# Feed-forward phase: per-engine order of the batch pipeline (split, projection, normalisation, gating, expert mixing, up/down matmuls) rearranged on Vector, Scalar and Tensor engines

A Trainium2 kernel in raw Bass, reviewed for correctness before it was run.

## The reference

~~~python
import numpy as np
import jax
import jax.numpy as jnp
def _softmax(x, axis=-1):
    return jax.nn.softmax(x, axis=axis)
def _gelu(x):
    return jax.nn.gelu(x, approximate=True)
def _silu(x):
    return jax.nn.silu(x)
def _sigmoid(x):
    return jax.nn.sigmoid(x)
def _layernorm(x, axis=-1, eps=1e-05):
    m = jnp.mean(x, axis=axis, keepdims=True)
    v = jnp.var(x, axis=axis, keepdims=True)
    return (x - m) / jnp.sqrt(v + eps)
def _scatter_add(tgt, idx, src, axis=0):
    return tgt.at[idx].add(src)
def _segment_sum(src, seg, n):
    return jax.ops.segment_sum(src, seg, n)
kernel_name = 'mk_hybrid_d1_jaxref_r8_5f7747'
def setup_inputs(seed: int=0):
    np.random.seed(seed)
    _w = jnp.asarray
    def _L0_attn_a_setup():
        import jax, jax.numpy as jnp
        import numpy as np
        HEADS = 16
        PHI = (1.0 + np.sqrt(5.0)) / 2.0
        def phi_bias(L):
            pos = jnp.arange(L, dtype=jnp.float32) * PHI % 1.0
            dist = jnp.abs(pos[:, None] - pos[None, :])
            return jnp.log(jnp.exp(-dist) + 1e-08)
        key = jax.random.key(seed)
        k1, k2, k3, k4 = jax.random.split(key, 4)
        B, L, D = (2, 256, 128)
        x = jax.random.normal(k1, (B, L, D), dtype=jnp.float32)
        w_qkv = jax.random.normal(k2, (D, 3 * D), dtype=jnp.float32) * D ** (-0.5)
        w_proj = jax.random.normal(k3, (D, D), dtype=jnp.float32) * D ** (-0.5)
        b_proj = jax.random.normal(k4, (D,), dtype=jnp.float32) * 0.01
        return {'x': x, 'w_qkv': w_qkv, 'w_proj': w_proj, 'b_proj': b_proj}
    _L0_attn_a_in = _L0_attn_a_setup()
    def _L0_attn_b_setup():
        import jax, jax.numpy as jnp
        import numpy as np
        import math
        B, N, DIM, H, DH, NNULL = (2, 256, 128, 16, 64, 2)
        SCALE = 8.0
        LN_EPS = 1e-05
        def _alibi_slopes(heads):
            start = 2.0 ** (-2.0 ** (-(math.log2(heads) - 3)))
            return np.array([start * start ** i for i in range(heads)], dtype=np.float32)
        def _l2norm(t):
            n = jnp.sqrt(jnp.sum(t * t, axis=-1, keepdims=True))
            return t / jnp.maximum(n, 1e-12)
        key = jax.random.key(seed)
        ks = jax.random.split(key, 6)
        inner = H * DH
        return {'x': jax.random.normal(ks[0], (B, N, DIM), dtype=jnp.float32), 'norm_g': jnp.ones((DIM,), jnp.float32), 'norm_b': jnp.zeros((DIM,), jnp.float32), 'Wq': jax.random.normal(ks[1], (DIM, inner), jnp.float32) * 0.02, 'Wkv': jax.random.normal(ks[2], (DIM, 2 * inner), jnp.float32) * 0.02, 'q_scale': jnp.ones((DH,), jnp.float32), 'k_scale': jnp.ones((DH,), jnp.float32), 'null_kv': jax.random.normal(ks[3], (H, 2 * NNULL, DH), jnp.float32), 'Wout': jax.random.normal(ks[4], (inner, DIM), jnp.float32) * 0.02}
    _L0_attn_b_in = _L0_attn_b_setup()
    def _L0_ffn_setup():
        import jax, jax.numpy as jnp
        import numpy as np
        B, S, H, F, E = (8, 256, 128, 512, 8)
        INIT_LAMBDA = 0.2
        key = jax.random.key(seed)
        ks = jax.random.split(key, 12)
        std = 0.02
        return {'hidden_states': jax.random.normal(ks[0], (B, S, H), jnp.float32), 'gate_w1': jax.random.normal(ks[1], (H, H), jnp.float32) * 0.01, 'gate_b1': jnp.zeros((H,), jnp.float32), 'gate_w2': jax.random.normal(ks[2], (E, H), jnp.float32) * 0.01, 'gate_b2': jnp.full((E,), INIT_LAMBDA, jnp.float32), 'W1': jax.random.normal(ks[3], (F, H), jnp.float32) * std, 'b1': jax.random.normal(ks[4], (F,), jnp.float32) * std, 'W2': jax.random.normal(ks[5], (H, F), jnp.float32) * std, 'b2': jax.random.normal(ks[6], (H,), jnp.float32) * std, 'TW1': jax.random.normal(ks[7], (E, F, H), jnp.float32) * std, 'Tb1': jax.random.normal(ks[8], (E, F), jnp.float32) * std, 'TW2': jax.random.normal(ks[9], (E, H, F), jnp.float32) * std, 'Tb2': jax.random.normal(ks[10], (E, H), jnp.float32) * std}
    _L0_ffn_in = _L0_ffn_setup()
    _d = {'L0_attn_a_x': _L0_attn_a_in['x'], 'L0_attn_a_w_qkv': _L0_attn_a_in['w_qkv'], 'L0_attn_a_w_proj': _L0_attn_a_in['w_proj'], 'L0_attn_a_b_proj': _L0_attn_a_in['b_proj'], 'L0_attn_b_norm_g': _L0_attn_b_in['norm_g'], 'L0_attn_b_norm_b': _L0_attn_b_in['norm_b'], 'L0_attn_b_Wq': _L0_attn_b_in['Wq'], 'L0_attn_b_Wkv': _L0_attn_b_in['Wkv'], 'L0_attn_b_q_scale': _L0_attn_b_in['q_scale'], 'L0_attn_b_k_scale': _L0_attn_b_in['k_scale'], 'L0_attn_b_null_kv': _L0_attn_b_in['null_kv'], 'L0_attn_b_Wout': _L0_attn_b_in['Wout'], 'L0_ffn_gate_w1': _L0_ffn_in['gate_w1'], 'L0_ffn_gate_b1': _L0_ffn_in['gate_b1'], 'L0_ffn_gate_w2': _L0_ffn_in['gate_w2'], 'L0_ffn_gate_b2': _L0_ffn_in['gate_b2'], 'L0_ffn_W1': _L0_ffn_in['W1'], 'L0_ffn_b1': _L0_ffn_in['b1'], 'L0_ffn_W2': _L0_ffn_in['W2'], 'L0_ffn_b2': _L0_ffn_in['b2'], 'L0_ffn_TW1': _L0_ffn_in['TW1'], 'L0_ffn_Tb1': _L0_ffn_in['Tb1'], 'L0_ffn_TW2': _L0_ffn_in['TW2'], 'L0_ffn_Tb2': _L0_ffn_in['Tb2']}
    _x0 = _d['L0_attn_a_x']
    _d['L0_attn_a_x'] = jax.random.normal(jax.random.fold_in(jax.random.key(seed), 1), (4, 1024, 128), dtype=_x0.dtype)
    del _x0
    return _d
def reference(L0_attn_a_x, L0_attn_a_w_qkv, L0_attn_a_w_proj, L0_attn_a_b_proj, L0_attn_b_norm_g, L0_attn_b_norm_b, L0_attn_b_Wq, L0_attn_b_Wkv, L0_attn_b_q_scale, L0_attn_b_k_scale, L0_attn_b_null_kv, L0_attn_b_Wout, L0_ffn_gate_w1, L0_ffn_gate_b1, L0_ffn_gate_w2, L0_ffn_gate_b2, L0_ffn_W1, L0_ffn_b1, L0_ffn_W2, L0_ffn_b2, L0_ffn_TW1, L0_ffn_Tb1, L0_ffn_TW2, L0_ffn_Tb2):
    def _L0_attn_a_ref(x, w_qkv, w_proj, b_proj):
        import jax, jax.numpy as jnp
        import numpy as np
        HEADS = 16
        PHI = (1.0 + np.sqrt(5.0)) / 2.0
        def phi_bias(L):
            pos = jnp.arange(L, dtype=jnp.float32) * PHI % 1.0
            dist = jnp.abs(pos[:, None] - pos[None, :])
            return jnp.log(jnp.exp(-dist) + 1e-08)
        B, L, D = x.shape
        H = HEADS
        Dh = D // H
        scale = Dh ** (-0.5)
        qkv = (x @ w_qkv).reshape(B, L, 3, H, Dh)
        q = jnp.transpose(qkv[:, :, 0], (0, 2, 1, 3))
        k = jnp.transpose(qkv[:, :, 1], (0, 2, 1, 3))
        v = jnp.transpose(qkv[:, :, 2], (0, 2, 1, 3))
        attn = jnp.einsum('bhid,bhjd->bhij', q, k) * scale
        attn = attn + phi_bias(L)[None, None]
        attn = jax.nn.softmax(attn, axis=-1)
        out = jnp.einsum('bhij,bhjd->bhid', attn, v)
        out = jnp.transpose(out, (0, 2, 1, 3)).reshape(B, L, D)
        return out @ w_proj + b_proj
    def _L0_attn_b_ref(x, norm_g, norm_b, Wq, Wkv, q_scale, k_scale, null_kv, Wout):
        import jax, jax.numpy as jnp
        import numpy as np
        import math
        B, N, DIM, H, DH, NNULL = (2, 256, 128, 16, 64, 2)
        SCALE = 8.0
        LN_EPS = 1e-05
        def _alibi_slopes(heads):
            start = 2.0 ** (-2.0 ** (-(math.log2(heads) - 3)))
            return np.array([start * start ** i for i in range(heads)], dtype=np.float32)
        def _l2norm(t):
            n = jnp.sqrt(jnp.sum(t * t, axis=-1, keepdims=True))
            return t / jnp.maximum(n, 1e-12)
        b, n, dim = x.shape
        h, dh, nn = (H, DH, NNULL)
        j = n + nn
        mu = jnp.mean(x, axis=-1, keepdims=True)
        var = jnp.mean((x - mu) ** 2, axis=-1, keepdims=True)
        xn = (x - mu) * jax.lax.rsqrt(var + LN_EPS) * norm_g + norm_b
        q = (xn @ Wq).reshape(b, n, h, dh).transpose(0, 2, 1, 3)
        kv = x @ Wkv
        k, v = jnp.split(kv, 2, axis=-1)
        k = k.reshape(b, n, h, dh).transpose(0, 2, 1, 3)
        v = v.reshape(b, n, h, dh).transpose(0, 2, 1, 3)
        null = null_kv.reshape(h, nn, 2, dh)
        nk = jnp.broadcast_to(null[:, :, 0, :][None], (b, h, nn, dh))
        nv = jnp.broadcast_to(null[:, :, 1, :][None], (b, h, nn, dh))
        k = jnp.concatenate([nk, k], axis=2)
        v = jnp.concatenate([nv, v], axis=2)
        q = _l2norm(q) * q_scale
        k = _l2norm(k) * k_scale
        sim = jnp.einsum('bhid,bhjd->bhij', q, k) * SCALE
        irow = jnp.arange(j - n, j)
        jcol = jnp.arange(j)
        bias = -jnp.abs(jcol[None, :] - irow[:, None]).astype(sim.dtype)
        slopes = jnp.asarray(_alibi_slopes(h))[:, None, None]
        sim = sim + slopes * bias
        causal = jnp.triu(jnp.ones((n, j), dtype=bool), k=j - n + 1)
        neg = jnp.finfo(sim.dtype).max
        sim = jnp.where(causal[None, None], -neg, sim)
        attn = jax.nn.softmax(sim, axis=-1)
        out = jnp.einsum('bhij,bhjd->bhid', attn, v)
        out = out.transpose(0, 2, 1, 3).reshape(b, n, h * dh)
        return out @ Wout
    def _L0_ffn_ref(hidden_states, gate_w1, gate_b1, gate_w2, gate_b2, W1, b1, W2, b2, TW1, Tb1, TW2, Tb2):
        import jax, jax.numpy as jnp
        import numpy as np
        B, S, H, F, E = (8, 256, 128, 512, 8)
        INIT_LAMBDA = 0.2
        x = hidden_states
        h = jax.nn.relu(jnp.einsum('bsh,oh->bso', x, gate_w1) + gate_b1)
        g = jnp.einsum('bso,eo->bse', h, gate_w2) + gate_b2
        g = g.mean(axis=1)
        mW1 = W1 + jnp.einsum('be,efh->bfh', g, TW1)
        mb1 = b1 + g @ Tb1
        mW2 = W2 + jnp.einsum('be,ehf->bhf', g, TW2)
        mb2 = b2 + g @ Tb2
        u = jax.nn.gelu(jnp.einsum('bsh,bfh->bsf', x, mW1) + mb1[:, None, :])
        out = jnp.einsum('bsf,bhf->bsh', u, mW2) + mb2[:, None, :]
        return out
    x = L0_attn_a_x
    x = x + _L0_attn_a_ref(_layernorm(x, axis=-1), L0_attn_a_w_qkv, L0_attn_a_w_proj, L0_attn_a_b_proj)
    x = x + _L0_ffn_ref(_layernorm(x, axis=-1), L0_ffn_gate_w1, L0_ffn_gate_b1, L0_ffn_gate_w2, L0_ffn_gate_b2, L0_ffn_W1, L0_ffn_b1, L0_ffn_W2, L0_ffn_b2, L0_ffn_TW1, L0_ffn_Tb1, L0_ffn_TW2, L0_ffn_Tb2)
    x = x + _L0_attn_b_ref(_layernorm(x, axis=-1), L0_attn_b_norm_g, L0_attn_b_norm_b, L0_attn_b_Wq, L0_attn_b_Wkv, L0_attn_b_q_scale, L0_attn_b_k_scale, L0_attn_b_null_kv, L0_attn_b_Wout)
    x = x + _L0_ffn_ref(_layernorm(x, axis=-1), L0_ffn_gate_w1, L0_ffn_gate_b1, L0_ffn_gate_w2, L0_ffn_gate_b2, L0_ffn_W1, L0_ffn_b1, L0_ffn_W2, L0_ffn_b2, L0_ffn_TW1, L0_ffn_Tb1, L0_ffn_TW2, L0_ffn_Tb2)
    return x
_drawn_inputs = setup_inputs
def setup_inputs(seed=0):
    import zlib
    import numpy as np
    out = dict(_drawn_inputs(seed))
    spreads = {'L0_attn_b_norm_g': (1.0, 0.6),
     'L0_attn_b_norm_b': (0.0, 0.8),
     'L0_attn_b_q_scale': (1.0, 0.6),
     'L0_attn_b_k_scale': (1.0, 0.6),
     'L0_ffn_gate_b1': (0.0, 0.8),
     'L0_ffn_gate_b2': (0.20000000298023224, 0.6)}
    factors = {'L0_attn_a_b_proj': 5.557,
     'L0_ffn_gate_w1': 8.0,
     'L0_ffn_gate_w2': 8.0,
     'L0_ffn_b1': 5.135,
     'L0_ffn_Tb1': 8.0,
     'L0_ffn_Tb2': 2.726}
    for name, (base, spread) in spreads.items():
        noise = np.random.default_rng([zlib.crc32(name.encode()), seed]).standard_normal(out[name].shape)
        drawn = base * np.exp(spread * noise) if base else spread * noise
        out[name] = jnp.asarray(drawn.astype(out[name].dtype))
    for name, factor in factors.items():
        out[name] = (out[name] * factor).astype(out[name].dtype)
    return out
~~~

## The kernel before

This version passed the check below.

Parts that the change does not touch are left out, as marked.

~~~python
from contextlib import ExitStack
import concourse.bass as bass
from concourse import mybir
F32 = mybir.dt.float32
F16 = mybir.dt.float16
BF16 = mybir.dt.bfloat16
ALU = mybir.AluOpType
ACT = mybir.ActivationFunctionType
AX = mybir.AxisListType
ds = bass.ds
P = 128
B, L, D = 4, 1024, 128
NT = L // P
HA, DA = 16, 8
HB, DB = 16, 64
NNULL = 2
FF, NE = 512, 8
FB = FF // P
EPS = 1e-5
A_QK = 6 * DA
A_M = A_QK
A_POS = A_M + 3
A_KPOS = A_POS + 3 * NT
A_ROWS = A_KPOS + 3 * NT
A_SPLIT_Q = [0, 0, 0, 1, 1, 2]
A_SPLIT_K = [0, 1, 2, 0, 1, 0]
def project_a(nc, t, d):
    with ExitStack() as c:
        def sb(n, s, dt): return c.enter_context(nc.sbuf_tensor(n, s, dt))
        def ps(n, s, dt): return c.enter_context(nc.psum_tensor(n, s, dt))
        def sem(n): return c.enter_context(nc.semaphore(n))
# ... lines 32 to 45 left out
        psV = ps("pa_psV", [P, L], F32)
        loaded, weights = sem("pa_loaded"), sem("pa_weights")
        var_ready, std_ready, xn_ready, psT_ready = sem("pa_var"), sem("pa_std"), sem("pa_xn"), sem("pa_psT")
        xnT_ready, qk_ready, v_ready = sem("pa_xnT"), sem("pa_qk"), sem("pa_v")
# ... lines 50 to 54 left out
        def _(sp):
            sp.dma_start(x[:], d["x_sorted"].rearrange("b (t p) e -> p b t e", p=P)).then_inc(loaded, 16)
            sp.dma_start(wqkv[:], d["w_qkv"]).then_inc(weights, 16)
            sp.dma_start(t["identf"][:], d["identf"]).then_inc(weights, 16)
# ... lines 59 to 67 left out
        def _(dve):
            v = nc.vector
            v.memset(t["v_a"][:, :, :, DA:DA + 1], 1.0)
            dve.wait_ge(loaded, 16)
            n_step = 3 + 2 * 4
            with dve.Fori(0, B) as b:
# ... lines 74 to 148 left out
FFN_LOADS = {"gate": ("gw1", "gb1", "gw2", "gb2row", "gb2col", "tb2", "b2", "ones"),
             "up": ("w1", "tb1", "b1", "tw1"), "down": ("w2", "tw2")}
def ffn_tiles(nc, c, name, project):
    def sb(n, s, dt): return c.enter_context(nc.sbuf_tensor(f"{name}_{n}", s, dt))
    t = {"tw1": sb("tw1", [P, NE, FF], F32), "tw2": sb("tw2", [P, NE, FF], F32),
# ... lines 154 to 156 left out
         "tb2": sb("tb2", [NE, D], F32), "b2": sb("b2", [1, D], F32), "ones": sb("ones", [1, P], F32)}
    if project:
        t.update({"wproj": sb("wproj", [P, D], F32), "bproj": sb("bproj", [P, D], F32),
                  "perm": sb("perm", [P, NT, L], BF16)})
# ... lines 161 to 180 left out
def ffn(nc, t, d, to, name, project):
    with ExitStack() as c:
        def sb(n, s, dt): return c.enter_context(nc.sbuf_tensor(f"{name}_{n}", s, dt))
        def ps(n, s, dt): return c.enter_context(nc.psum_tensor(f"{name}_{n}", s, dt))
        opart = sb("opart", [P, 3, NT, P], BF16) if project else None
        orest = sb("orest", [P, NT, P], F32) if project else None
        oT = sb("oT", [P, L], F32) if project else None
        stats, mv = sb("stats", [P, NT, 6], F32), sb("mv", [P, NT, 2], F32)
        var, std, rstd = (sb(n, [P, NT], F32) for n in ("var", "std", "rstd"))
# ... lines 190 to 200 left out
        mb1 = [sb(f"mb1{i}", [P, FB], F32) for i in range(2)]
        mb2 = [sb(f"mb2{i}", [P, D], F32) for i in range(2)]
        u = sb("u", [P, 2, FB, 512], F32)
        psT = ps("psT", [P, L], F32)
        psG = ps("psG", [P, L], F32)
        psU = [ps(f"psU{i}", [P, 512], F32) for i in range(2)]
        psD = [ps(f"psD{i}", [P, 512], F32) for i in range(2)]
        s = {n: c.enter_context(nc.semaphore(f"{name}_{n}")) for n in (
            "opart oT_turned oT_copied projected x_in var_ready std_ready xn_ready xn_turned xnT_copied gated relu "
            "hwide g_summed gcol_summed g_ready gcol_ready mb2_summed mw1_ready mb1_ready mw2_ready mb2_ready "
            "up gelu down x_done step stored proj_loaded gate_loaded up_loaded down_loaded").split()}
        def loaded(engine, what):
            names = ("wproj", "bproj", "perm", "x", "x", "x", "x") if what == "proj" else FFN_LOADS[what]
            if what != "proj" or project:
                engine.wait_ge(s[what + "_loaded"], 16 * len(names))
        with nc.Block() as block:
            @block.vector
            def _(dve):
                v = nc.vector
                st = Steps(s["step"], 0)
                def run(ins):
                    dve.wait_ge(s["step"], st.after(ins))
                def x_of(b):
                    return t["x"][:, b, :, :]
                def split_out(b):
                    if b >= B:
                        return
                    o = t["o_a"][:, :, b * HA:(b + 1) * HA, :].rearrange("p t h e -> p t (h e)")
                    if b:
                        dve.wait_ge(s["oT_turned"], b)
                    run(v.tensor_copy(opart[:, 0, :, :], o))
                    run(v.tensor_tensor(orest[:], o, opart[:, 0, :, :], ALU.subtract))
                    run(v.tensor_copy(opart[:, 1, :, :], orest[:]))
                    v.tensor_tensor(opart[:, 2, :, :], orest[:], opart[:, 1, :, :], ALU.subtract).then_inc(s["opart"], 1)
                    loaded(dve, "proj")
                    run(v.tensor_tensor(x_of(b), x_of(b), t["bproj"][:].unsqueeze(1).broadcast_to([P, NT, D]), ALU.add))
                def normalize(b):
                    if project:
                        dve.wait_ge(s["projected"], b + 1)
                        v.tensor_tensor(x_of(b), x_of(b), psG[:].rearrange("p (t e) -> p t e", e=D), ALU.add)\
                         .then_inc(s["x_in"], 1)
                        dve.wait_ge(s["x_in"], b + 1)
                    for i in range(NT):
                        ins = v.bn_stats(stats[:, i, :], t["x"][:, b, i, :])
                    run(ins)
# ... lines 246 to 257 left out
                    dve.wait_ge(s["xn_ready"], b + 1)
                def gate(b):
                    dve.wait_ge(s["relu"], 2 * b + 2)
                    run(v.tensor_tensor(hmean[:], hsum[:, 0:1], hsum[:, 1:2], ALU.add))
                    v.tensor_scalar(hwide[:], hmean[:].broadcast_to([P, P]), 1.0 / L, None, ALU.mult)\
                     .then_inc(s["hwide"], 1)
                    dve.wait_ge(s["g_summed"], b + 1)
                    v.tensor_tensor(g[:], psG[:, 0:NE], t["gb2row"][:], ALU.add).then_inc(s["g_ready"], 1)
                    dve.wait_ge(s["g_ready"], b + 1)
                def mix(dst, src, base, ready):
                    for e in range(NE):
                        ins = v.scalar_tensor_tensor(out=dst[:], in0=src[:, e, :], scalar=g[:, e:e + 1],
                                                     in1=(base if e == 0 else dst)[:], op0=ALU.mult, op1=ALU.add)
                        if e < NE - 1:
                            run(ins)
                    ins.then_inc(ready, 1)
                def weights(b):
                    if b >= 2:
                        dve.wait_ge(s["down"], 2 * b - 2)
                    mix(mw1[b % 2], t["tw1"], t["w1"], s["mw1_ready"])
                    run(v.tensor_tensor(gb[:], t["tb1"][:], g[:].unsqueeze(1).broadcast_to([P, FB, NE]), ALU.mult))
                    run(v.tensor_reduce(mb1[b % 2][:], gb[:], AX.X, ALU.add))
                    v.tensor_tensor(mb1[b % 2][:], mb1[b % 2][:], t["b1"][:], ALU.add).then_inc(s["mb1_ready"], 1)
                    mix(mw2[b % 2], t["tw2"], t["w2"], s["mw2_ready"])
                    dve.wait_ge(s["mb2_summed"], b + 1)
                    v.tensor_copy(mb2[b % 2][:], psG[:, 0:D]).then_inc(s["mb2_ready"], 1)
                    dve.wait_ge(s["mb2_ready"], b + 1)
                    run(v.tensor_tensor(x_of(b), x_of(b), mb2[b % 2][:].unsqueeze(1).broadcast_to([P, NT, D]), ALU.add))
                def add_down(b, j):
                    xh = t["x"][:, b, j * 4:j * 4 + 4, :]
                    dve.wait_ge(s["down"], 2 * b + j + 1)
                    v.tensor_tensor(xh, xh, psD[j][:].rearrange("p (t e) -> p t e", e=D), ALU.add).then_inc(s["x_done"], 1)
                if project:
                    split_out(0)
                normalize(0)
                loaded(dve, "gate")
                gate(0)
                loaded(dve, "up")
                loaded(dve, "down")
                if project:
                    split_out(1)
                weights(0)
                for b in range(B):
                    if b + 1 < B:
                        normalize(b + 1)
                        gate(b + 1)
                        if project:
                            split_out(b + 2)
                        weights(b + 1)
                    add_down(b, 0)
                    add_down(b, 1)
            @block.scalar
            def _(act):
                a = nc.scalar
                def copy_out(b):
                    act.wait_ge(s["oT_turned"], b + 1)
                    if b:
                        act.wait_ge(s["projected"], b)
                    a.activation(oT[:], psT[:], ACT.Copy).then_inc(s["oT_copied"], 1)
                def root(b):
                    act.wait_ge(s["var_ready"], b + 1)
                    a.activation(std[:], var[:], ACT.Sqrt).then_inc(s["std_ready"], 1)
                def copy_xn(b):
                    act.wait_ge(s["xn_turned"], b + 1)
                    if b >= 2:
                        act.wait_ge(s["up"], 8 * b - 8)
                    a.activation(xnT[b % 2][:], psT[:], ACT.Copy).then_inc(s["xnT_copied"], 1)
                def gate(b):
                    for j in range(2):
                        act.wait_ge(s["gated"], 2 * b + j + 1)
                        if b or j:
                            act.wait_ge(s["relu"], 2 * b + j)
                        if b and j == 0:
                            act.wait_ge(s["hwide"], b)
                        a.activation(hrelu[:], psG[:, j * 512:j * 512 + 512], ACT.Relu, bias=t["gb1"][:, 0:1],
                                     accum_out=hsum[:, j:j + 1]).then_inc(s["relu"], 1)
                    act.wait_ge(s["gcol_summed"], b + 1)
                    a.activation(gcol[:], psG[0:NE, 512:512 + P], ACT.Identity, bias=t["gb2col"][:, 0:1])\
                     .then_inc(s["gcol_ready"], 1)
                def gelu(b, j):
                    if j == 0:
                        act.wait_ge(s["mb1_ready"], b + 1)
                    if b:
                        act.wait_ge(s["down"], 2 * b - 1 + j)
                    for f in range(FB):
                        act.wait_ge(s["up"], 8 * b + 4 * j + f + 1)
                        a.activation(u[:, j, f, :], psU[f % 2][:], ACT.Gelu_apprx_tanh, bias=mb1[b % 2][:, f:f + 1])\
                         .then_inc(s["gelu"], 1)
                if project:
                    copy_out(0)
                root(0)
                copy_xn(0)
                loaded(act, "gate")
                gate(0)
                for b in range(B):
                    more = b + 1 < B
                    if more and project:
                        copy_out(b + 1)
                    if more and not project:
                        root(b + 1)
                    gelu(b, 0)
                    if more and project:
                        root(b + 1)
                    if more:
                        copy_xn(b + 1)
                    gelu(b, 1)
                    if more:
                        gate(b + 1)
            @block.tensor
            def _(pe):
                m = nc.tensor
                def turn_out(b):
                    pe.wait_ge(s["opart"], b + 1)
                    if b:
                        pe.wait_ge(s["xnT_copied"], b)
                    for j in range(2):
                        for i in range(NT):
                            for k in range(3):
                                ins = m.matmul(psT[:, j * 512:j * 512 + 512], opart[:, k, i, :],
                                               t["perm"][:, i, j * 512:j * 512 + 512],
                                               start=(i == k == 0), stop=(i == NT - 1 and k == 2))
                    ins.then_inc(s["oT_turned"], 1)
                def project_out(b):
                    pe.wait_ge(s["oT_copied"], b + 1)
                    if b:
                        pe.wait_ge(s["mb2_ready"], b)
                    for i in range(NT):
                        ins = m.matmul(psG[:, i * P:(i + 1) * P], oT[:, i * P:(i + 1) * P], t["wproj"][:],
                                       start=True, stop=True)
                    ins.then_inc(s["projected"], 1)
                def turn_xn(b):
                    pe.wait_ge(s["xn_ready"], b + 1)
                    if project:
                        pe.wait_ge(s["oT_copied"], b + 1)
                    elif b:
# ... lines 393 to 395 left out
                    ins.then_inc(s["xn_turned"], 1)
                def gate(b):
                    pe.wait_ge(s["xnT_copied"], b + 1)
                    if project:
                        pe.wait_ge(s["x_in"], b + 1)
                    if b:
                        pe.wait_ge(s["mb2_ready"], b)
                        pe.wait_ge(s["gcol_ready"], b)
                    for j in range(2):
                        m.matmul(psG[:, j * 512:j * 512 + 512], t["gw1"][:], xnT[b % 2][:, j * 512:j * 512 + 512],
                                 start=True, stop=True).then_inc(s["gated"], 1)
                def gates(b):
                    pe.wait_ge(s["relu"], 2 * b + 2)
                    pe.wait_ge(s["hwide"], b + 1)
                    m.matmul(psG[:, 0:NE], hwide[:], t["gw2"][:], start=True, stop=True).then_inc(s["g_summed"], 1)
                    m.matmul(psG[0:NE, 512:512 + P], t["gw2"][:], hwide[:], start=True, stop=True)\
                     .then_inc(s["gcol_summed"], 1)
                    pe.wait_ge(s["gcol_ready"], b + 1)
                    pe.wait_ge(s["g_ready"], b + 1)
                    m.matmul(psG[:, 0:D], gcol[:], t["tb2"][:], start=True, stop=False)
                    m.matmul(psG[:, 0:D], t["ones"][0:1, :], t["b2"][:], start=False, stop=True)\
                     .then_inc(s["mb2_summed"], 1)
                def up(b, j):
                    if j == 0:
                        pe.wait_ge(s["mw1_ready"], b + 1)
                    for f in range(FB):
                        n = 8 * b + 4 * j + f
                        if n >= 2:
                            pe.wait_ge(s["gelu"], n - 1)
                        m.matmul(psU[f % 2][:], mw1[b % 2][:, f * P:(f + 1) * P], xnT[b % 2][:, j * 512:j * 512 + 512],
                                 start=True, stop=True).then_inc(s["up"], 1)
                def down(b, j):
                    pe.wait_ge(s["gelu"], 8 * b + 4 * j + 4)
                    if j == 0:
                        pe.wait_ge(s["mw2_ready"], b + 1)
                    if b:
                        pe.wait_ge(s["x_done"], 2 * b - 1 + j)
                    for i in range(4):
                        for f in range(FB):
                            ins = m.matmul(psD[j][:, i * P:(i + 1) * P], u[:, j, f, i * P:(i + 1) * P],
                                           mw2[b % 2][:, f * P:(f + 1) * P], start=(f == 0), stop=(f == FB - 1))
                    ins.then_inc(s["down"], 1)
                if project:
                    loaded(pe, "proj")
                    turn_out(0)
                    project_out(0)
                turn_xn(0)
                loaded(pe, "gate")
                gate(0)
                gates(0)
                for b in range(B):
                    more = b + 1 < B
                    if more and project:
                        turn_out(b + 1)
                        project_out(b + 1)
                    up(b, 0)
                    if more:
                        turn_xn(b + 1)
                    up(b, 1)
                    if more:
                        gate(b + 1)
                    down(b, 0)
                    if more:
                        gates(b + 1)
                    down(b, 1)
            @block.sync
            def _(sp):
                if project:
                    for b in range(B):
                        sp.dma_start(t["x"][:, b], d["x"][b].rearrange("(t p) e -> p t e", p=P)).then_inc(s["proj_loaded"], 16)
                        if b == 0:
                            for n in ("bproj", "perm", "wproj"):
                                of = d[n].broadcast_to([P, D]) if n == "bproj" else d[n]
                                sp.dma_start(t[n][:], of).then_inc(s["proj_loaded"], 16)
                for what, names in FFN_LOADS.items():
                    for n in names:
                        of = d[n].broadcast_to([P, NE]) if n == "gb2row" else d[n]
                        sp.dma_start(t[n][:], of).then_inc(s[what + "_loaded"], 16)
                for b in range(B):
                    sp.wait_ge(s["x_done"], 2 * b + 2)
                    sp.dma_start(to[b].rearrange("(t p) e -> p t e", p=P), t["x"][:, b, :, :]).then_inc(s["stored"], 16)
                sp.wait_ge(s["stored"], 16 * B)
def attend_a(nc, t, d, g):
    NPAIR = HA
    NLOAD = 12 * 16
    NCONST = 4
    AHEAD = 6
    LAST = NT - 1 - AHEAD // 2
    TURN = LAST + 2
    VW = 32
    def events(i):
        out = []
        for kb in range(NT):
            ahead = 1 if kb <= LAST else 2
            if i + ahead < NPAIR:
                out += [(kb, "max", j) for j in range(2)]
            if kb == 3 and i > 0:
                out.append((kb, "out", 0))
            if kb == TURN and i + 1 < NPAIR:
                out.append((kb, "turn", 0))
        return out
# ... lines 497 to 505 left out
    with ExitStack() as c:
        def sb(n, s, dt): return c.enter_context(nc.sbuf_tensor(n, s, dt))
        def ps(n, s, dt): return c.enter_context(nc.psum_tensor(n, s, dt))
        def sem(n): return c.enter_context(nc.semaphore(n))
# ... lines 510 to 523 left out
        psO = ps("aa_psO", [P, 512], F32)
        (consts, loaded, s_ready, exp_done, near_done, pv_done, use_ready, use_done, m_split, m_loaded,
         v_zeroed, m_zeroed, v_staged, oT_ready, inverted) = (t["sems_a"][n] for n in A_SEMS)
        block = c.enter_context(nc.Block())
        @block.sync
        def _(sp):
            def load(b):
                for i in range(6):
                    for side, to, of in ((0, q, A_SPLIT_Q[i]), (1, k, A_SPLIT_K[i])):
                        src = d["parts"][ds(g * 4 + b * 2 + side, 1), of, :, :].rearrange("o (h e) q -> e (o h) q", e=DA)
                        sp.dma_start(to[i * DA:(i + 1) * DA, b * HA:(b + 1) * HA, :], src).then_inc(loaded, 16)
            load(0)
            sp.dma_start(k[A_M:A_ROWS], d["a_krows"].unsqueeze(1).broadcast_to([A_ROWS - A_M, 2 * HA, L]))\
# ... lines 537 to 540 left out
            sp.dma_start(t["identb"][:], d["identb"]).then_inc(consts, 16)
            sp.wait_ge(loaded, NLOAD)
            load(1)
            for p in range(NPAIR):
# ... lines 545 to 548 left out
                sp.wait_ge(m_loaded, 48 * p + 48)
            sp.wait_ge(loaded, 2 * NLOAD)
        @block.gpsimd
        def _(pool):
# ... lines 553 to 559 left out
            def pair(i, odd):
                for kb in range(NT):
                    pool.wait_ge(exp_done, (i * NT + kb) * 4 + 3 + kb // (NT // 2))
                    p = prob[:, kb % 4, :, kb * P:(kb + 1) * P]
                    nc.gpsimd.tensor_tensor(p, p, near[:, kb, :].unsqueeze(1).broadcast_to([P, 2, P]), ALU.mult)\
                      .then_inc(near_done, 1)
                    if kb == 3 and i < NPAIR - 1:
                        stage(i + 1, 1 - odd)
            stage(0, 0)
# ... lines 569 to 572 left out
        def _(act):
# ... lines 574 to 579 left out
            def pair(i, odd):
                for kb in range(NT):
                    at = i * NT + kb
                    for h in range(2):
                        for half in range(2):
                            act.wait_ge(s_ready, at * 4 + 2 * h + half + 1)
                            if h == half == 0 and at >= 4:
                                act.wait_ge(pv_done, at - 3)
                            nc.scalar.activation(prob[:, kb % 4, h, half * 512:half * 512 + 512],
                                                 psS[(at * 4 + 2 * h + half) % 3][:],
                                                 ACT.Exp).then_inc(exp_done, 1)
                    if kb == 1 and i > 0:
                        take_out(i - 1, 1 - odd)
            for i in range(NPAIR):
# ... lines 594 to 596 left out
        def _(dve):
            v = nc.vector
            def maximum(p, tile, r, which):
                dve.wait_ge(use_ready, r + 1)
                if tile == 0 and p > 0:
                    dve.wait_ge(m_split, 4 * p)
                v.tensor_reduce(mx[:, tile:tile + 1], psM[which][:], AX.X, ALU.max,
# ... lines 604 to 613 left out
            def take_turned(p):
# ... lines 615 to 618 left out
                v.tensor_copy(mT[:], psM[which][0:3 * 2 * NT, 0:P // 2].bitcast(BF16)).then_inc(use_done, 1)
            def normalize(i, r, which):
                o = psM[which][:, 0:4 * P].rearrange("p (c g e) -> p c g e", c=NT // 2, e=VW)
                dve.wait_ge(use_ready, r + 1)
# ... lines 623 to 631 left out
            def pair(i, odd):
                for kb, kind, tile in events(i):
                    r, which = use(i, kb, kind, tile)
                    if kind == "max" and kb <= LAST:
                        maximum(i + 1, AHEAD + 2 * kb + tile, r, which)
                        if kb == LAST and tile == 1:
                            split(i + 1, r)
                    elif kind == "max":
# ... lines 640 to 642 left out
                    else:
                        normalize(i - 1, r, which)
            v.memset(mparts[:], 0.0).then_inc(m_zeroed, 1)
            dve.wait_ge(m_zeroed, 1)
# ... lines 647 to 652 left out
            for i in range(NPAIR):
                pair(i, i % 2)
            normalize(NPAIR - 1, start[NPAIR], start[NPAIR] % 2)
        @block.tensor
        def _(pe):
# ... lines 658 to 673 left out
            def max_scores(p, tile, r, which):
                if tile == 0:
                    pe.wait_ge(loaded, NLOAD * (p // (HA // 2) + 1))
                if r >= 2:
                    pe.wait_ge(use_done, r - 1)
# ... lines 679 to 684 left out
            def turn_max(p):
# ... lines 686 to 688 left out
                mm.transpose(psM[which][:, 0:P // 2].bitcast(BF16),
                             mparts[:].rearrange("p s t -> p (s t)"), t["identb"][:]).then_inc(use_ready, 1)
            def turn_out(i, r, which):
                pe.wait_ge(oT_ready, i + 1)
                pe.wait_ge(use_done, r - 1)
# ... lines 694 to 712 left out
            def pair(i, odd):
                these = events(i)
                for kb in range(NT):
                    todo = [e for e in these if e[0] == kb]
                    steps = scores(i, kb)
                    for n in range(2):
                        next(steps)
                        for e in todo[n:] if n else todo[:1]:
                            r, which = use(i, *e)
                            if e[1] == "max" and kb <= LAST:
                                max_scores(i + 1, AHEAD + 2 * kb + e[2], r, which)
                            elif e[1] == "max":
# ... lines 725 to 727 left out
                            else:
                                turn_out(i - 1, r, which)
                    if kb >= 2:
                        values(i, kb - 2, odd)
# ... lines 732 to 741 left out
            values(NPAIR - 1, NT - 1, 1)
            turn_out(NPAIR - 1, start[NPAIR], start[NPAIR] % 2)
A_SEMS = ("consts loaded s_ready exp_done near_done pv_done use_ready use_done m_split m_loaded v_zeroed "
          "m_zeroed v_staged oT_ready inverted").split()
def attention_a(nc, t, d):
    with ExitStack() as c:
        t["sems_a"] = {n: c.enter_context(nc.semaphore("aa_" + n)) for n in A_SEMS}
# ... lines 749 to 751 left out
HALF = HB // 2
B_BIAS = 3
B_BLOCK = 3 * NT
B_M = DB + B_BIAS + B_BLOCK
B_ROWS = B_M + 3
UNITS = NT * (NT + 1) // 2 * P // 512
BLOCKS = [(q, kb) for q in range(NT) for kb in range(q + 1)]
MAX_TILES = [[(7, 0)], [(6, 0)], [(5, 0)], [(4, 0)], [(3, 0), (2, 512)], [(1, 0), (0, 256)]]
USES = len(MAX_TILES) + 1
NULL_COL = 512
T_P1, T_P1B, T_P2, T_M = 0, 32, 64, 96
RING = 6
LAG = 3
LO_POOL = (0, 1, 5, 7)
B_SEMS = ("rows proj q_sq k_sq summed rooted rn q_normed k_normed q_scaled q_hi k_hi v_hi "
# ... lines 767 to 769 left out
def tiles_b(nc, c):
    def sb(n, s, dt): return c.enter_context(nc.sbuf_tensor("tb_" + n, s, dt))
    return {
# ... lines 773 to 785 left out
        "norm_sems": {n: c.enter_context(nc.semaphore("bn_" + n)) for n in ("dve", "var", "std", "pe", "pad")},
        "sems": {n: c.enter_context(nc.semaphore("b_" + n)) for n in B_SEMS},
    }
def load_b(nc, t, d):
    s = t["norm_sems"]
    with ExitStack() as c:
        def sb(n, s, dt): return c.enter_context(nc.sbuf_tensor("lb_" + n, s, dt))
# ... lines 793 to 795 left out
        sq = sb("sq", [P, HB, NNULL], F32)
        root = sb("root", [P, HB, NNULL], F32)
        halves = sb("halves", [P, P], F32)
        nv = sb("nv", [T_M, HB, DB + 1], F32)
        nvp = sb("nvp", [T_M, HB, DB + 1], F16)
        diag = sb("diag", [T_M, NT], F32)
        psN = c.enter_context(nc.psum_tensor("lb_psN", [P, 512], F32))
        landed, step, rooted, summed = (c.enter_context(nc.semaphore("lb_" + n)) for n in ("landed", "step", "root", "sum"))
# ... lines 804 to 826 left out
        def _(act):
            act.wait_ge(summed, 1)
            nc.scalar.activation(root[:], psN[:, 0:HB * NNULL].rearrange("p (h n) -> p h n", n=NNULL), ACT.Sqrt)\
              .then_inc(rooted, 1)
        @block.vector
        def _(dve):
# ... lines 833 to 847 left out
            dve.wait_ge(rooted, 1)
            run(v.tensor_scalar(root[:], root[:], 1e-12, None, ALU.max))
            run(v.reciprocal(root[:], root[:]))
            run(v.tensor_tensor(nk[:], nk[:], root[:], ALU.mult))
            run(v.tensor_copy(t["null_a"][:], nk[:]))
            run(v.tensor_tensor(t["null_b"][0:DB], nk[0:DB], t["null_a"][0:DB], ALU.subtract))
def norm_b(nc, t, b):
    s = t["norm_sems"]
    with ExitStack() as c:
        def sb(n, s, dt): return c.enter_context(nc.sbuf_tensor("nb_" + n, s, dt))
# ... lines 858 to 860 left out
        psT = [c.enter_context(nc.psum_tensor(f"nb_psT{i}", [P, L], F32)) for i in range(2)]
# ... lines 862 to 891 left out
def project_b(nc, t, d, hf):
    s = t["sems"]
    W = HALF * DB
    with ExitStack() as c:
        def sb(n, s, dt): return c.enter_context(nc.sbuf_tensor("pb_" + n, s, dt))
        sq = sb("sq", [P, 2, 2, HALF, DB], F32)
        ss = sb("ss", [P, 2, 2, HALF], F32)
        root = sb("root", [P, 2, 2, HALF], F32)
        rn = sb("rn", [P, 2, 2, HALF], F32)
        qn = sb("qn", [P, 2, HALF, DB], F32)
# ... lines 902 to 905 left out
        ps = [[c.enter_context(nc.psum_tensor(f"pb_ps{n}{i}", [P, HALF, DB], F32)) for i in range(2)] for n in "qkv"]
        psX = [c.enter_context(nc.psum_tensor(f"pb_psX{i}", [P, HALF, P], F16)) for i in range(2)]
        with nc.Block() as block:
# ... lines 909 to 923 left out
            def _(pe):
                m = nc.tensor
                for i in range(NT + 2):
                    if i < NT:
                        for j, (x, w, done) in enumerate((("xqT", "wq", "q_normed"), ("xlT", "wk", "k_normed"),
# ... lines 929 to 931 left out
                            m.matmul(ps[j][i % 2][:].rearrange("p h e -> p (h e)"), t[x][:, i * P:(i + 1) * P],
                                     t[w][:, ds(hf * W, W)], start=True, stop=True).then_inc(s["proj"], 1)
                    if i >= 2:
                        k = i - 2
# ... lines 936 to 949 left out
            def _(act):
                a = nc.scalar
                for i in range(NT + 2):
                    if i < NT:
                        for j, name in enumerate(("q_sq", "k_sq")):
                            act.wait_ge(s["proj"], i * 3 + j + 1)
                            if i >= 2:
                                act.wait_ge(s["summed"], (i - 2) * 2 + j + 1)
                            a.activation(sq[:, i % 2, j], ps[j][i % 2][:], ACT.Square).then_inc(s[name], 1)
                        act.wait_ge(s["proj"], i * 3 + 3)
                        a.activation(t["v1"][:, i, :, 0:DB], ps[2][i % 2][:], ACT.Copy).then_inc(s["v_hi"], 1)
                    if 1 <= i <= NT:
# ... lines 962 to 970 left out
                    if i < NT:
                        act.wait_ge(s["summed"], i * 2 + 2)
                        a.activation(root[:, i % 2], ss[:, i % 2], ACT.Sqrt).then_inc(s["rooted"], 1)
                    if i >= 2:
                        k = i - 2
# ... lines 976 to 995 left out
            def _(dve):
                v = nc.vector
                for i in range(NT + 2):
# ... lines 999 to 1011 left out
                    if i < NT:
                        dve.wait_ge(s["rooted"], i + 1)
                        v.tensor_scalar(root[:, i % 2], root[:, i % 2], 1e-12, None, ALU.max).then_inc(s["rn"], 1)
                        dve.wait_ge(s["rn"], i * 2 + 1)
                        v.reciprocal(rn[:, i % 2], root[:, i % 2]).then_inc(s["rn"], 1)
                        dve.wait_ge(s["rn"], i * 2 + 2)
                        for j, (to, name) in enumerate(((qn, "q_normed"), (kn, "k_normed"))):
                            if j == 0 and i >= 2:
                                dve.wait_ge(s["q_scaled"], i - 1)
                            if j == 1 and i >= 2:
                                dve.wait_ge(s["k_lo"], i - 1)
                            v.tensor_tensor(to[:, i % 2], ps[j][i % 2][:],
# ... lines 1024 to 1030 left out
def attend_b(nc, t):
    s = t["sems"]
    with ExitStack() as c:
        def sb(n, s, dt): return c.enter_context(nc.sbuf_tensor("ab_" + n, s, dt))
        def ps(n, s, dt): return c.enter_context(nc.psum_tensor("ab_" + n, s, dt))
# ... lines 1036 to 1051 left out
        LO_DVE = [u for u in range(UNITS) if u not in LO_POOL]
# ... lines 1053 to 1056 left out
        SPLIT = 2
        EARLY = {6: [0], 7: [1], 8: [2]}
        LATE = {0: [3, 4], 1: [5], 5: [6]}
# ... lines 1060 to 1063 left out
        with nc.Block() as block:
            @block.tensor
            def _(pe):
# ... lines 1067 to 1069 left out
                def scores(n, par, u):
# ... lines 1071 to 1074 left out
                    S = psS[(par + u) % 2]
# ... lines 1076 to 1084 left out
                def max_tile(n, par, k):
                    M = psM[(par + k) % 2]
# ... lines 1087 to 1107 left out
                def values(n, par, u):
# ... lines 1109 to 1122 left out
                    for i, (q, kb) in enumerate(BLOCKS[4 * u:4 * u + 4]):
# ... lines 1124 to 1128 left out
                        ins = m.matmul(out, lo[:, r, cols], v1, start=False, stop=(q == kb), skip_group_check=True)
                        if q == kb and q % 4 == 3:
                            ins.then_inc(s["o_ready"], 1)
                    if u == UNITS - 1:
# ... lines 1133 to 1219 left out
            def _(dve):
                v = nc.vector
                def max_tile(n, par, k):
                    M = psM[(par + k) % 2]
# ... lines 1224 to 1269 left out
def out_b(nc, t, hf, b):
    s = t["sems"]
    C = HALF * DB // P
    with ExitStack() as c:
        oT = c.enter_context(nc.sbuf_tensor("ob_oT", [P, 2, C * P], F32))
        psT = [c.enter_context(nc.psum_tensor(f"ob_psT{i}", [P, C * P], F32)) for i in range(2)]
        psX = [c.enter_context(nc.psum_tensor(f"ob_psX{i}", [P, P], F32)) for i in range(2)]
# ... lines 1277 to 1317 left out
def attention_b(nc, t, d):
    with nc.Fori(0, B) as b:
        norm_b(nc, t, b)
        with nc.Fori(0, 2) as hf:
            project_b(nc, t, d, hf)
            with nc.sbuf_tensor("o_b", [P, NT, HALF * DB], F32) as o_b:
# ... lines 1324 to 1327 left out
def hybrid_layer(nc, d):
    def sb(c, n, s, dt): return c.enter_context(nc.sbuf_tensor(n, s, dt))
    d["parts"] = nc.dram_tensor("parts", (2 * B, 3, P, L), BF16, kind="Internal").ap()
    d["mid"] = nc.dram_tensor("mid", (B, L, D), F32, kind="Internal").ap()
# ... lines 1332 to 1447 left out
def kernel(**inputs):
# ... lines 1449 to 1462 left out
    d = {n: nc.dram_tensor(f"in_{n}_dram", v.shape, mybir.dt.from_np(v.dtype), kind="ExternalInput").ap()
         for n, v in arrays.items()}
    d["out"] = nc.dram_tensor("out_0_dram", (B, L, D), F32, kind="ExternalOutput").ap()
# ... lines 1466 to 1469 left out
~~~

## The change

The feed-forward phase is pipelined over four batches, and this version pulls most of the preparation of a batch (projecting the attention output, normalising) a full stage ahead, with a `prepare` helper on each engine. Transposition and gating of batch b+1 then run before the up matmuls of batch b, and `gates(b + 1)` sits between the two halves of up. The copy of the mixed second bias out of PSUM moves to just after the first weight mix, so the shared `psG` is released sooner. Arithmetic and buffers stay the same; only the issue order per engine changes.

~~~diff
--- before.py
+++ after.py
@@ -222,10 +222,8 @@
                     dve.wait_ge(s["step"], st.after(ins))
                 def x_of(b):
                     return t["x"][:, b, :, :]
                 def split_out(b):
-                    if b >= B:
-                        return
                     o = t["o_a"][:, :, b * HA:(b + 1) * HA, :].rearrange("p t h e -> p t (h e)")
                     if b:
                         dve.wait_ge(s["oT_turned"], b)
                     run(v.tensor_copy(opart[:, 0, :, :], o))
@@ -274,37 +272,37 @@
                 def weights(b):
                     if b >= 2:
                         dve.wait_ge(s["down"], 2 * b - 2)
                     mix(mw1[b % 2], t["tw1"], t["w1"], s["mw1_ready"])
+                    dve.wait_ge(s["mb2_summed"], b + 1)
+                    v.tensor_copy(mb2[b % 2][:], psG[:, 0:D]).then_inc(s["mb2_ready"], 1)
                     run(v.tensor_tensor(gb[:], t["tb1"][:], g[:].unsqueeze(1).broadcast_to([P, FB, NE]), ALU.mult))
                     run(v.tensor_reduce(mb1[b % 2][:], gb[:], AX.X, ALU.add))
                     v.tensor_tensor(mb1[b % 2][:], mb1[b % 2][:], t["b1"][:], ALU.add).then_inc(s["mb1_ready"], 1)
                     mix(mw2[b % 2], t["tw2"], t["w2"], s["mw2_ready"])
-                    dve.wait_ge(s["mb2_summed"], b + 1)
-                    v.tensor_copy(mb2[b % 2][:], psG[:, 0:D]).then_inc(s["mb2_ready"], 1)
                     dve.wait_ge(s["mb2_ready"], b + 1)
                     run(v.tensor_tensor(x_of(b), x_of(b), mb2[b % 2][:].unsqueeze(1).broadcast_to([P, NT, D]), ALU.add))
                 def add_down(b, j):
                     xh = t["x"][:, b, j * 4:j * 4 + 4, :]
                     dve.wait_ge(s["down"], 2 * b + j + 1)
                     v.tensor_tensor(xh, xh, psD[j][:].rearrange("p (t e) -> p t e", e=D), ALU.add).then_inc(s["x_done"], 1)
-                if project:
-                    split_out(0)
-                normalize(0)
+                def prepare(b):
+                    if b < B:
+                        if project:
+                            split_out(b)
+                        normalize(b)
+                prepare(0)
                 loaded(dve, "gate")
                 gate(0)
                 loaded(dve, "up")
                 loaded(dve, "down")
-                if project:
-                    split_out(1)
                 weights(0)
+                prepare(1)
                 for b in range(B):
                     if b + 1 < B:
-                        normalize(b + 1)
                         gate(b + 1)
-                        if project:
-                            split_out(b + 2)
                         weights(b + 1)
+                        prepare(b + 2)
                     add_down(b, 0)
                     add_down(b, 1)
             @block.scalar
             def _(act):
@@ -330,8 +328,9 @@
                         if b and j == 0:
                             act.wait_ge(s["hwide"], b)
                         a.activation(hrelu[:], psG[:, j * 512:j * 512 + 512], ACT.Relu, bias=t["gb1"][:, 0:1],
                                      accum_out=hsum[:, j:j + 1]).then_inc(s["relu"], 1)
+                def gates(b):
                     act.wait_ge(s["gcol_summed"], b + 1)
                     a.activation(gcol[:], psG[0:NE, 512:512 + P], ACT.Identity, bias=t["gb2col"][:, 0:1])\
                      .then_inc(s["gcol_ready"], 1)
                 def gelu(b, j):
@@ -342,28 +341,28 @@
                     for f in range(FB):
                         act.wait_ge(s["up"], 8 * b + 4 * j + f + 1)
                         a.activation(u[:, j, f, :], psU[f % 2][:], ACT.Gelu_apprx_tanh, bias=mb1[b % 2][:, f:f + 1])\
                          .then_inc(s["gelu"], 1)
-                if project:
-                    copy_out(0)
-                root(0)
+                def prepare(b):
+                    if b < B:
+                        if project:
+                            copy_out(b)
+                        root(b)
+                prepare(0)
                 copy_xn(0)
                 loaded(act, "gate")
                 gate(0)
+                gates(0)
+                prepare(1)
                 for b in range(B):
-                    more = b + 1 < B
-                    if more and project:
-                        copy_out(b + 1)
-                    if more and not project:
-                        root(b + 1)
+                    if b + 1 < B:
+                        copy_xn(b + 1)
+                        gate(b + 1)
                     gelu(b, 0)
-                    if more and project:
-                        root(b + 1)
-                    if more:
-                        copy_xn(b + 1)
+                    if b + 1 < B:
+                        gates(b + 1)
                     gelu(b, 1)
-                    if more:
-                        gate(b + 1)
+                    prepare(b + 2)
             @block.tensor
             def _(pe):
                 m = nc.tensor
                 def turn_out(b):
@@ -434,31 +433,33 @@
                         for f in range(FB):
                             ins = m.matmul(psD[j][:, i * P:(i + 1) * P], u[:, j, f, i * P:(i + 1) * P],
                                            mw2[b % 2][:, f * P:(f + 1) * P], start=(f == 0), stop=(f == FB - 1))
                     ins.then_inc(s["down"], 1)
-                if project:
-                    loaded(pe, "proj")
-                    turn_out(0)
-                    project_out(0)
+                def prepare(b):
+                    if project and b < B:
+                        turn_out(b)
+                        project_out(b)
+                loaded(pe, "proj")
+                prepare(0)
                 turn_xn(0)
                 loaded(pe, "gate")
                 gate(0)
                 gates(0)
+                prepare(1)
                 for b in range(B):
-                    more = b + 1 < B
-                    if more and project:
-                        turn_out(b + 1)
-                        project_out(b + 1)
+                    if b + 1 < B:
+                        turn_xn(b + 1)
+                        gate(b + 1)
                     up(b, 0)
-                    if more:
-                        turn_xn(b + 1)
+                    if b + 1 < B:
+                        gates(b + 1)
                     up(b, 1)
-                    if more:
-                        gate(b + 1)
                     down(b, 0)
-                    if more:
-                        gates(b + 1)
+                    if project and b + 2 < B:
+                        turn_out(b + 2)
                     down(b, 1)
+                    if project and b + 2 < B:
+                        project_out(b + 2)
             @block.sync
             def _(sp):
                 if project:
                     for b in range(B):
~~~

## The check

The check is the build for the chip, then a run in the instruction-level simulator with its race detector on. The run must end, and the outputs must be finite and agree with the reference within bounds. The ways it can end:

A. it passes
B. a data race: two accesses to the same memory (SBUF, PSUM or DRAM) that nothing orders, a PSUM bank conflict among them
C. a semaphore race: a wait that different increments can meet, or an increment or clear that is not ordered with a wait and can change what the wait sees
D. deadlock or hang: instructions wait on each other for ever, whether the build finds the cycle, the simulator stops, or the run times out
E. NaN or inf turns up in an output or on the way
F. wrong values: finite, but they differ from the reference by more than the check allows
G. a read of memory that was never written or still holds another tile's data, or an access out of bounds
H. the build refuses the kernel: no space, an operand or instruction that the hardware rules do not allow, or a check of the builder such as low-precision accumulation
I. the chip stops the program with an error

## The review, before the run

All of the change is order, so deadlock is the first risk. Reuse of the shared PSUM tensors `psT` and `psG` is the second.

**Deadlock, first trips.**
- Vector: split(0), normalize(0), gate(0), weights(0), split(1), normalize(1).
- `weights(0)` needs `mb2_summed` 1. PE issues that in `gates(0)`, before `prepare(1)`. It needs `gcol_ready` 1, which Scalar gives in `gates(0)`, also before its `prepare(1)`.
- `normalize(1)` needs `projected` 2. `project_out(1)` needs `oT_copied` 2 (`copy_out(1)`) and `mb2_ready` 1. Both are reachable.

**Deadlock, steady trip b.**
- PE `turn_xn(b+1)` needs `xn_ready` b+2, produced by Vector's `prepare(b+1)` one trip earlier, ahead of `add_down(b-1)`.
- PE `gate(b+1)` needs `xnT_copied` b+2, `x_in` b+2, `mb2_ready` b+1 and `gcol_ready` b+1. All precede it.
- `up(b,0)` needs `gelu`. Scalar reaches `gelu(b,0)` after `gate(b+1)`, whose matmuls PE issued before `up(b,0)`.
- `gates(b+1)` on PE waits for Scalar's `gates(b+1)`, which sits right after `gelu(b,0)`. All four of its up matmuls are already issued.
- `down(b,0)` needs `x_done` 2b-1, from `add_down(b-1,0)`. That follows `normalize(b+1)`, which needs `project_out(b+1)` at the end of PE trip b-1. That trip's `down(b-1,1)` needs only `x_done` 2b-2. There is no cycle.
- `turn_out(b+2)` needs `opart` b+3. Vector's `split_out(b+2)` waits only for `oT_turned` b+2, from the previous trip.
- Tail: with b=2, `prepare(4)` is empty on Vector and Scalar, and PE tests `b + 2 < B`. At b=1, `project_out(3)` matches `normalize(3)`. Increments and waits agree.
- Without projection, PE `prepare` does nothing, and `loaded(pe, "proj")` returns without a wait because of `if what != "proj" or project`.

**`psG`.**
- `project_out(b+2)` overwrites both banks. It waits for `mb2_ready` b+2; `gates(b+1)` already waited for `gcol_ready` and `relu`.
- `gate(b+2)` then waits for `x_in` b+3, so Vector has read the projection.
- In `gates`, Vector reads bank 0 and Scalar reads bank 1. The bias matmul into `psG[:, 0:D]` waits for both reads. The earlier copy still waits for `mb2_summed`, so there is no bank conflict.

**`psT`.** The order is turn_out(b), copy_out(b), turn_xn(b), copy_xn(b). `turn_out` waits for `xnT_copied` b and `turn_xn` for `oT_copied` b+1.

**Other reuse.**
- `mw1`, `mw2`, `mb1` with index b%2: `weights(b)` waits for `down` 2b-2, the end of batch b-2, which also covers its gelu reads.
- `mb2[b % 2]` is read and written on Vector only; the `mb2_ready` wait still precedes its read.
- `xnT[b % 2]`: `up` >= 8b-8 means all of batch b-2. At b=3 that is 16, met in PE trip 1.
- `xn`: `normalize(b+1)` follows Vector's `gate(b)`, which implies `xn_turned` b+1.
- `hsum`, `hwide`, `gcol`: Scalar waits for `hwide`. PE `gate(b+1)` waits for `mb2_ready` and `gcol_ready` of batch b before `gated` releases the next writers.
- `opart` and `oT` are guarded by `oT_turned` and `projected`.
- `u`, `psU` and `psD` guards are unchanged in form and still count correctly.

**Same-engine hazards.** The `mb2_ready` wait no longer implies that the last `mix` into `mw2`, which reads `g`, has finished. The `run(...)` on the `x_of(b)` addition still follows that mix in Vector order, before `gate(b+1)` rewrites `g`. Existing code already relies on this, as in the `bn_stats` run where only the last is waited for.

**Semaphores, values, build.** Each changed counter has a single incrementing engine, and DMA counters are waited for only at their totals. The additions into `x` keep their order: projection bias, projection, normalise, `mb2`, down. No tile or shape changes.

The least trusted place is `project_out(b+2)` against the earlier `mb2` copy. The numbers above close it.

A 92%, B 2%, C 1%, D 3%, E 0.3%, F 1%, G 0.3%, H 0.3%, I 0.1%

Forecast: A

## The result

The version passed the check.

## An earlier try

An earlier version of this change deadlocked:

~~~text
DeadlockException: Deadlock detected!
simulate(): machine quiescent with 26 timeline(s) still parked — deadlock:
  core 0 I-6524: parked on SemWait { wait: SyncWait { sync_type: semaphore, id: 143, ant_name: Some("f1_g_summed"), wait_mode: sem_ge_imm, wait_value: Some(2), wait_reg: None }, receive_overhead_ns: 7 }
  core 0 I-6526: parked on DeviceAcquire { device: Engine { engine: DVE, component: WAIT_STAGE }, role: OTHER, parts: DeviceParts { mask: 65535, mode: 0 } }
  core 0 I-6528: parked on DeviceAcquire { device: Engine { engine: DVE, component: WAIT_STAGE }, role: OTHER, parts: DeviceParts { mask: 65535, mode: 0 } }
  core 0 I-6530: parked on DeviceAcquire { device: Engine { engine: DVE, component: WAIT_STAGE }, role: OTHER, parts: DeviceParts { mask: 65535, mode: 0 } }
  core 0 I-6532: parked on DeviceAcquire { device: Engine { engine: DVE, component: WAIT_STAGE }, role: OTHER, parts: DeviceParts { mask: 65535, mode: 0 } }
  core 0 I-6534: parked on DeviceAcquire { device: Engine { engine: DVE, component: WAIT_STAGE }, role: OTHER, parts: DeviceParts { mask: 65535, mode: 0 } }
[cut]
~~~

From that version to this one:

~~~diff
--- before.py
+++ after.py
@@ -323,18 +323,19 @@
                 def gate(b):
                     for j in range(2):
                         act.wait_ge(s["gated"], 2 * b + j + 1)
                         if b or j:
                             act.wait_ge(s["relu"], 2 * b + j)
                         if b and j == 0:
                             act.wait_ge(s["hwide"], b)
                         a.activation(hrelu[:], psG[:, j * 512:j * 512 + 512], ACT.Relu, bias=t["gb1"][:, 0:1],
                                      accum_out=hsum[:, j:j + 1]).then_inc(s["relu"], 1)
+                def gates(b):
                     act.wait_ge(s["gcol_summed"], b + 1)
                     a.activation(gcol[:], psG[0:NE, 512:512 + P], ACT.Identity, bias=t["gb2col"][:, 0:1])\
                      .then_inc(s["gcol_ready"], 1)
                 def gelu(b, j):
                     if j == 0:
                         act.wait_ge(s["mb1_ready"], b + 1)
                     if b:
                         act.wait_ge(s["down"], 2 * b - 1 + j)
                     for f in range(FB):
@@ -344,24 +345,27 @@
                 def prepare(b):
                     if b < B:
                         if project:
                             copy_out(b)
                         root(b)
                 prepare(0)
                 copy_xn(0)
                 loaded(act, "gate")
                 gate(0)
+                gates(0)
                 prepare(1)
                 for b in range(B):
                     if b + 1 < B:
                         copy_xn(b + 1)
                         gate(b + 1)
                     gelu(b, 0)
+                    if b + 1 < B:
+                        gates(b + 1)
                     gelu(b, 1)
                     prepare(b + 2)
             @block.tensor
             def _(pe):
                 m = nc.tensor
                 def turn_out(b):
                     pe.wait_ge(s["opart"], b + 1)
                     if b:
                         pe.wait_ge(s["xnT_copied"], b)
~~~

## Which parts matter

Each of these was run through the same check:

- the change without its part at lines 226 to 227 (from `if b >= B:`) of the kernel before: passed the check
- the change without its part at lines 278 to 283 (from `run(v.tensor_tensor(gb[:], t["tb1"][:], g[:].unsqueeze(1).broadcast_to`) of the kernel before: passed the check
- the change without its part at lines 290 to 307 (from `if project:`) of the kernel before: was refused by the build ("IndexError: slice (Some(64), Some(80), None) for dimension 2 is out of range [0, 64] for [128, 8, 64, 8] /   line 1344, in hybrid_layer: ffn(nc, t, d, d["mid"], "f1", True) /   line 217, in ffn: @block.vector")

## Why

The change alters only the order on each engine, so the question is whether each wait can be met by something an engine reaches earlier.

**Scalar and PE around the second gate stage.** This is where the earlier try stopped.
- There, Scalar's `gate(b)` still ended with `act.wait_ge(s["gcol_summed"], b + 1)` and the `gcol` activation behind it.
- In Scalar's trip b=0 the order was `copy_xn(1)`, `gate(1)`, then `gelu(0, 0)`, so Scalar waited for `gcol_summed` 2 ahead of any gelu.
- In PE's trip b=0 the order is `turn_xn(1)`, `gate(1)`, `up(0, 0)`, then `gates(1)`, and only `gates(1)` raises `gcol_summed` to 2.
- In `up(0, 0)` at f=2, n is 2, so `pe.wait_ge(s["gelu"], n - 1)` needs one gelu, which stands behind Scalar's wait. That closes the cycle.

Vector was a victim. Its trip b=0 `gate(1)` waits for `g_summed` 2, from the same `gates(1)`. That is the printed line with `f1_g_summed` and `wait_value: Some(2)`. The visible trace shows only Vector; the Scalar and PE ends come from counting.

The step to this version moves the `gcol` work into `gates(b)` after `gelu(b, 0)`. PE issues all four matmuls of `up(b, 0)` before `gates(b + 1)`, so those gelus finish without it.

**Projection against the down results.** In trip b Vector runs `prepare(b + 2)` before `add_down(b, 0)`, and its `normalize` waits for `projected` b+3.
- PE raises it in `project_out(b + 2)`, after `down(b, 1)` in the same trip.
- `down(b, 1)` needs `x_done` 2b, from the previous Vector trip, so there is no cycle.
- Placed after `down(b + 1, 0)`, which needs `x_done` 2b+1 from `add_down(b, 0)`, `project_out(b + 2)` would deadlock by the same count (not run).

**Splitting one batch further ahead.** `turn_out(b + 2)` needs `split_out(b + 2)`, which follows `weights(b + 1)` on Vector. That needs `down` 2b and `mb2_summed` b+2. PE gives both before `turn_out(b + 2)`.

**Reuse of `psG`.** `project_out` overwrites both banks after `pe.wait_ge(s["mb2_ready"], b)`, and `gates` waited for `gcol_ready` and `g_ready` before its last matmuls. `gate` then waits for `x_in`, raised when Vector has read the projection. In this order the `mb2_ready` wait in `project_out` is also implied: `turn_out` waits for `opart`, which Vector raises in `split_out` after its own `mb2_ready` wait in `weights`.

**Reuse of `psT`.** `turn_out(b + 2)` waits for `xnT_copied` b+2, and `turn_xn` waits for `oT_copied`. The two producers alternate.

**The parts left out.**
- Keeping `if b >= B:` in `split_out` passed, so it is redundant beside the test in `prepare`.
- Leaving the `mb2` copy after the second mix also passed, so moving it is not needed to pass the check.
- Keeping Vector's old call order without the guard was refused by the build. In the old order trip b=2 calls `split_out(4)`, whose slice 64 to 80 is outside the 64 of `o_a`. So removing the guard needs a test around the calls, here the one in `prepare`.

The third run stopped at build time, so it does not tell whether Vector's old order would run against the new Scalar and PE orders. Nothing shown says whether any of this is faster.

## On a chip

The pass does not exercise the chip's own timing: the PSUM page says that two engines on one bank and quadrant at the same moment raise an error and can return wrong data, and here the semaphore waits, together with each engine's own order, keep them apart. By the code those waits hold at any engine speed, but no chip run is shown. The effect of the new Scalar order on activation table loads, and so on speed, is also open.

## The review in hindsight

The forecast was right. The deciding step was that Scalar's `gates(b+1)` "sits right after `gelu(b,0)`. All four of its up matmuls are already issued", which is the property the earlier, deadlocked version lacked.

Two weaknesses remain. The review named "`project_out(b+2)` against the earlier `mb2` copy" as the least trusted place. The version with the copy left late also passed, while the earlier try died over where Scalar waits for `gcol_summed`; the position of that wait relative to `gelu(b, 0)` deserved the rank.

It also said that Vector's `split_out(b+2)` "waits only for `oT_turned` b+2". That looks only at the function's own wait. On Vector it stands behind `weights(b+1)`, which waits for `down` 2b and `mb2_summed` b+2. PE supplies both before `turn_out(b+2)`, so the conclusion stands, but that check was not written down.

## What to carry to other kernels

When work is moved between stages on several in-order engines, list each engine's trip in order and check that every wait is met by something that does not itself stand behind a later instruction of the waiter. A helper that joins two stages can be safe in one order and deadlock in another, as the `gcol` work inside Scalar's `gate` did once `gate(b + 1)` came before `gelu(b, 0)`. The engine named in a deadlock trace may be only a victim, so follow the semaphore to its producer and ask what that producer waits for. Remove an end-of-range guard only together with the calls that run past the range.
